# A change to a kernel

A Trainium2 kernel in Tile for eight cores. Each change is traced through the code before it is run; then its result is given, and at the end why.

## The inputs

From the reference program:

~~~python
kernel_name = 'mk_xattn_ffn_d1_seqx_r2_36c7b2'
~~~

The reference program's inputs, by name, type and shape, before any split over the cores:

~~~text
x: bfloat16 [32, 100, 512]
ctx_1024: bfloat16 [32, 722, 512]
L0_xattn_WQ: bfloat16 [512, 512]
L0_xattn_WK: bfloat16 [512, 512]
L0_xattn_WV: bfloat16 [512, 512]
L0_xattn_Wfc: bfloat16 [512, 512]
L0_xattn_bfc: bfloat16 [512]
L0_ffn_gate_w: bfloat16 [16, 512]
L0_ffn_Wg: bfloat16 [16, 1024, 512]
L0_ffn_Wu: bfloat16 [16, 1024, 512]
L0_ffn_Wd: bfloat16 [16, 512, 1024]
L0_ffn_Ws_g: bfloat16 [1024, 512]
L0_ffn_Ws_u: bfloat16 [1024, 512]
L0_ffn_Ws_d: bfloat16 [512, 1024]
~~~

## The kernel

This version passes the check below.

~~~python
import concourse.bass as bass
import concourse.tile as tile
from concourse import mybir
from concourse.masks import make_identity
from concourse.replica_groups import get_cc_xor_peer_info
BF = mybir.dt.bfloat16
F32 = mybir.dt.float32
ALU = mybir.AluOpType
ACT = mybir.ActivationFunctionType
AX = mybir.AxisListType.X
P = 128
NB = 4
T = 100
D = 512
DC = D // P
H = 16
DK = 32
E = 16
EL = 2
F = 1024
FC = F // P
CAP = 12
NT = NB * T
R = 8
SL = NB * CAP
NEG = -1e30
GROUP = [list(range(8))]
SEGS = [(0, 0, 0, 12, 0), (1, 0, 12, 4, 0), (1, 1, 0, 8, 4), (2, 1, 8, 8, 0), (2, 2, 0, 4, 8), (3, 2, 4, 12, 0)]
BLOCKS = {0: [0], 1: [0, 1], 2: [1, 2], 3: [2]}
def input_shard_spec():
    ax = ("core_a", "core_b", "hbm")
    return {
        "x": (ax, None, None),
        "ctx_1024": (ax, None, None),
        "L0_ffn_Wg": (ax, None, None),
        "L0_ffn_Wu": (ax, None, None),
        "L0_ffn_Wd": (ax, None, None),
    }
def kernel(tc, ins, outs):
    nc = tc.nc
    out = outs[0]
    x, ctx = ins["x"], ins["ctx_1024"]
    from contextlib import ExitStack
    es = ExitStack()
    with es:
        cp = es.enter_context(tc.tile_pool(name="const", bufs=1))
        wp = es.enter_context(tc.tile_pool(name="wts", bufs=1))
        ap = es.enter_context(tc.tile_pool(name="acts", bufs=1))
        sp = es.enter_context(tc.tile_pool(name="small", bufs=4))
        tp = es.enter_context(tc.tile_pool(name="tmp", bufs=3))
        att = ExitStack()
        aw = att.enter_context(tc.tile_pool(name="att", bufs=1))
        at = att.enter_context(tc.tile_pool(name="attmp", bufs=2))
        pp = es.enter_context(tc.tile_pool(name="ps", bufs=3, space=bass.MemoryType.PSUM))
        def ps(tag, shape, dt=F32):
            return pp.tile(shape, dt, name="ps_" + tag, tag=tag, bufs={"s": 2, "t": 2, "m": 2, "d": 2}[tag])
        xt = aw.tile([T, NB, D], BF, name="xt")
        ct = aw.tile([T, NB, D], BF, name="ct")
        bfc = cp.tile([T, D], BF, name="bfc")
        gw = cp.tile([E, D], BF, name="gw")
        for g in range(2):
            bs = slice(2 * g, 2 * g + 2)
            nc.sync.dma_start(out=xt[:, bs, :], in_=x[bs, :, :].rearrange("b t d -> t b d"))
            nc.scalar.dma_start(out=ct[:, bs, :], in_=ctx[bs, 0:T, :].rearrange("b t d -> t b d"))
        def wload(name, src, rows, cols, wp=wp):
            t = wp.tile([P, cols // P, rows], BF, name=name)
            nc.sync.dma_start_transpose(out=t[:], in_=src)
            return t
        nc.scalar.dma_start(out=gw[:], in_=ins["L0_ffn_gate_w"][:, :])
        wk = aw.tile([P, DC, D], BF, name="wk")
        for g in range(2):
            os_ = slice(g * D // 2, (g + 1) * D // 2)
            nc.sync.dma_start_transpose(out=wk[:, :, os_], in_=ins["L0_xattn_WK"][os_, :])
        wq = wload("wq", ins["L0_xattn_WQ"][:, :], D, D, aw)
        wv = wload("wv", ins["L0_xattn_WV"][:, :], D, D, aw)
        nc.scalar.dma_start(out=bfc[:], in_=ins["L0_xattn_bfc"][:].unsqueeze(0).to_broadcast([T, D]))
        wfc = wload("wfc", ins["L0_xattn_Wfc"][:, :], D, D, aw)
        wsg = wload("wsg", ins["L0_ffn_Ws_g"][:, :], F, D)
        wsu = wload("wsu", ins["L0_ffn_Ws_u"][:, :], F, D)
        wsd = wload("wsd", ins["L0_ffn_Ws_d"][:, :], D, F)
        wg, wu, wd = [], [], []
        for e in range(EL):
            wg.append(wload("wg%d" % e, ins["L0_ffn_Wg"][e, :, :], F, D))
            wu.append(wload("wu%d" % e, ins["L0_ffn_Wu"][e, :, :], F, D))
        for e in range(EL):
            wd.append(wload("wd%d" % e, ins["L0_ffn_Wd"][e, :, :], D, F))
        zero = cp.tile([P, D], BF, name="zero")
        nc.vector.memset(zero[:].bitcast(F32), 0.0)
        ident = cp.tile([P, P], BF, name="ident")
        make_identity(nc, ident[:])
        mask = cp.tile([T, T], F32, name="mask")
        nc.gpsimd.memset(mask[:], 0.0)
        nc.gpsimd.affine_select(out=mask[:], in_=mask[:], compare_op=ALU.is_ge, fill=NEG, base=0,
                                pattern=[[-1, T]], channel_multiplier=1)
        nhalf = cp.tile([T, NB], F32, name="nhalf")
        nc.vector.memset(nhalf[:], -0.5)
        onesP = cp.tile([P, T], F32, name="onesP")
        nc.vector.memset(onesP[:], 1.0)
        def stats(src, mv):
            st = sp.tile([T, 6], F32, name="st")
            nc.vector.bn_stats(st[:], src)
            nc.vector.bn_aggr(mv, st[:])
        def rstd_of(var, r, n):
            nc.gpsimd.tensor_scalar(r, var, 1e-5, None, op0=ALU.add)
            nc.gpsimd.tensor_tensor(r, r, nhalf[:, :n], op=ALU.pow)
        man = ExitStack()
        man.enter_context(tc.manual_schedule(engines={mybir.EngineType.PE, mybir.EngineType.DVE, mybir.EngineType.Activation,
                                             mybir.EngineType.Pool}))
        kz = aw.tile([P, DC, 4, NT], BF, name="kz")
        for o in range(DC):
            (nc.vector if o < 2 else nc.gpsimd).memset(kz[:, o, :, :].bitcast(F32), 0.0)
        va = aw.tile([T, NB, H, DK + 1], BF, name="va")
        nc.gpsimd.memset(va[:, :, :, DK:DK + 1], 1.0)
        identf = cp.tile([P, P], F32, name="identf")
        make_identity(nc, identf[:])
        kT = aw.tile([P, DC, NT], BF, name="kT")
        qT = aw.tile([P, DC, NT], BF, name="qT")
        xT = aw.tile([P, DC, NT], BF, name="xT")
        cT = aw.tile([P, DC, NT], BF, name="cT")
        def warm(n, tag="s"):
            pz = ps(tag, [P, D])
            for _ in range(n):
                nc.tensor.matmul(pz[:], zero[:, 0:P], zero[:], start=True, stop=True)
        warm(8)
        for b in range(NB):
            pc = ps("t", [P, DC, T], BF)
            for c in range(DC):
                nc.tensor.transpose(pc[:, c, :], ct[:, b, c * P:(c + 1) * P], ident[:T, :T])
            nc.scalar.copy(cT[:, :, b * T:(b + 1) * T], pc[:])
        mv1 = cp.tile([T, NB, 2], F32, name="mv1")
        rs1 = []
        def kz_copy(o):
            for i in range(4):
                s = slice(32 * i, 32 * i + 32)
                nc.vector.tensor_copy(kz[s, o, i, :], kT[s, o, :])
        def stats1(g):
            for b in (2 * g, 2 * g + 1):
                stats(xt[:, b, :], mv1[:, b, :])
            r = sp.tile([T, 2], F32, name="rstd2")
            rstd_of(mv1[:, 2 * g:2 * g + 2, 1], r[:], 2)
            rs1.append(r)
        def norm1(b):
            xn = at.tile([T, H, DK], BF, name="xn" if b < 2 else "yn")[:].rearrange("p h k -> p (h k)")
            nc.vector.tensor_scalar(xn, xt[:, b, :], mv1[:, b, 0:1], rs1[b // 2][:, b % 2:b % 2 + 1],
                                    op0=ALU.subtract, op1=ALU.mult)
            return xn
        def tr1(b, xn):
            px = ps("t", [P, DC, T], BF)
            for c in range(DC):
                nc.tensor.transpose(px[:, c, :], xn[:, c * P:(c + 1) * P], ident[:T, :T])
            (nc.scalar.copy if b % 2 else nc.vector.tensor_copy)(xT[:, :, b * T:(b + 1) * T], px[:])
        pvs = {}
        def st_v(b, half):
            if half == 0:
                pvs[b] = ps("d", [T, D])
            pv = pvs[b]
            for c in (2 * half, 2 * half + 1):
                nc.tensor.matmul(pv[:], cT[:, c, b * T:(b + 1) * T], wv[:, c, :], start=c == 0, stop=c == DC - 1)
        def st_vc(b):
            nc.scalar.copy(va[:, b, :, 0:DK], pvs[b][:].rearrange("p (h k) -> p h k", k=DK))
        gwT = cp.tile([P, DC, E], F32, name="gwT")
        gsum = cp.tile([T, E], F32, name="gsum")
        pg = ps("d", [P, DC, E], BF)
        for c in range(DC):
            nc.tensor.transpose(pg[:, c, :], gw[:, c * P:(c + 1) * P], ident[:E, :E])
        stats1(0)
        stats1(1)
        nc.vector.tensor_copy(gwT[:], pg[:])
        xn = [norm1(b) for b in range(NB)]
        for o in range(DC):
            pk = ps("m", [P, NT])
            for c in range(DC):
                nc.tensor.matmul(pk[:], wk[:, c, o * P:(o + 1) * P], cT[:, c, :], start=c == 0, stop=c == DC - 1)
            nc.scalar.copy(kT[:, o, :], pk[:])
            if o in (1, 2):
                tr1(2 * o - 2, xn[2 * o - 2])
                tr1(2 * o - 1, xn[2 * o - 1])
        for o in range(DC):
            kz_copy(o)
        for o in range(DC):
            pq = ps("m", [P, NT])
            for c in range(DC):
                nc.tensor.matmul(pq[:], wq[:, c, o * P:(o + 1) * P], xT[:, c, :], start=c == 0, stop=c == DC - 1)
            nc.scalar.mul(qT[:, o, :], pq[:], DK ** -0.5)
        x1 = ap.tile([T, NB, D], F32, name="x1")
        for b in range(2):
            nc.gpsimd.tensor_tensor(x1[:, b, :], xt[:, b, :], bfc[:], op=ALU.add)
        jv = cp.tile([T, CAP], F32, name="jv")
        nc.gpsimd.iota(jv[:], pattern=[[1, CAP]], base=1, channel_multiplier=0, allow_small_or_imprecise_dtypes=True)
        wmat = ap.tile([T, NB, 2, EL, R, 16], BF, name="wmat")
        nc.gpsimd.memset(wmat[:].rearrange("p b k e r i -> p (b k e r i)").bitcast(F32), 0.0)
        hh = ap.tile([T, NB, D], BF, name="hh")
        hT = ap.tile([P, DC, NT], BF, name="hT")
        lg = ap.tile([T, NB, E], F32, name="lg")
        NU = 2 * NB
        pex, pTs, yns, yTs, zs, rsb = {}, {}, {}, {}, {}, {}
        sps, negs = {}, {}
        def st_s(j):
            b, o = divmod(j, 4)
            bs = slice(b * T, (b + 1) * T)
            s_ps = ps("s", [T, 4, T])
            if j >= 7:
                nc.tensor.matmul(s_ps[:], zero[:, 0:T], zero[:, 0:4 * T], start=True, stop=True)
            nc.tensor.matmul(s_ps[:], qT[:, o, bs], kz[:, o, :, bs], start=True, stop=True)
            sps[j] = s_ps
        def st_m(j):
            s_ps = sps.pop(j)
            nm = sp.tile([T, 4], F32, name="nm")
            neg = at.tile([T, 4, T], F32, name="neg", bufs=4)
            for i in range(4):
                nc.vector.tensor_tensor_reduce(neg[:, i, :], s_ps[:, i, :], mask[:], -1.0, 3e38, op0=ALU.add,
                                               op1=ALU.min, accum_out=nm[:, i:i + 1])
            if j < 4 * NB - 1:
                nc.gpsimd.tensor_tensor(neg[:], neg[:], nm[:].unsqueeze(2).to_broadcast([T, 4, T]), op=ALU.subtract)
            negs[j] = neg, nm
        def st_e(j):
            b, o = divmod(j, 4)
            if o == 0:
                pex[b] = at.tile([T, H, T], BF, name="pex")
            neg, nm = negs.pop(j)
            if j < 4 * NB - 1:
                nc.scalar.activation(pex[b][:, 4 * o:4 * o + 4, :], neg[:], ACT.Exp, scale=-1.0)
            else:
                for i in range(4):
                    nc.scalar.activation(pex[b][:, 4 * o + i, :], neg[:, i, :], ACT.Exp, bias=nm[:, i:i + 1], scale=-1.0)
        def st_b(b, g):
            if g == 0:
                pTs[b] = at.tile([T, H, T], BF, name="pT")
            pt = ps("t", [T, 8, T], BF)
            for h in range(8):
                nc.tensor.transpose(pt[:, h, :], pex[b][:, 8 * g + h, :], ident[:T, :T])
            (nc.scalar.copy if 2 * b + g < NU - 2 else nc.vector.tensor_copy)(pTs[b][:, 8 * g:8 * g + 8, :], pt[:])
        pys = {}
        def st_c(b, g):
            if g == 0:
                yns[b] = at.tile([T, H, DK], BF, name="yn")
            pys[b, g] = py = ps("m", [T, 8, DK + 1])
            for h in range(8):
                nc.tensor.matmul(py[:, h, :], pTs[b][:, 8 * g + h, :], va[:, b, 8 * g + h, :], start=True, stop=True)
        def st_cd(b, g):
            py = pys.pop((b, g))
            ri = sp.tile([T, 8], F32, name="ri")
            nc.vector.reciprocal(ri[:], py[:, :, DK])
            nc.vector.tensor_tensor(yns[b][:, 8 * g:8 * g + 8, :], py[:, :, 0:DK],
                                    ri[:].unsqueeze(2).to_broadcast([T, 8, DK]), op=ALU.mult)
        def st_d0(b, halves=(0, 1)):
            if halves[0] == 0:
                yTs[b] = ps("d", [P, DC, T], BF), at.tile([P, DC, T], BF, name="yT")
            pyT, yT = yTs[b]
            ynf = yns[b][:].rearrange("p h k -> p (h k)")
            cs = slice(2 * halves[0], 2 * halves[-1] + 2)
            for c in range(DC)[cs]:
                nc.tensor.transpose(pyT[:, c, :], ynf[:, c * P:(c + 1) * P], ident[:T, :T])
            nc.vector.tensor_copy(yT[:, cs, :], pyT[:, cs, :])
        def st_res(b, tag):
            rsb[b] = ps(tag, [T, D])
            nc.tensor.matmul(rsb[b][:], ident[:T, :T], xt[:, b, :], start=True, stop=False)
            nc.tensor.matmul(rsb[b][:], ident[:T, :T], bfc[:], start=False, stop=False)
        def st_fc(b):
            if b < 2:
                rsb[b] = ps("d", [T, D])
            for c in range(DC):
                nc.tensor.matmul(rsb[b][:], yTs[b][1][:, c, :], wfc[:, c, :], start=b < 2 and c == 0, stop=c == DC - 1)
        def st_x1(b):
            if b < 2:
                nc.vector.tensor_tensor(x1[:, b, :], rsb[b][:], x1[:, b, :], op=ALU.add)
            else:
                nc.scalar.copy(x1[:, b, :], rsb[b][:])
        mv2 = cp.tile([T, NB, 2], F32, name="mv2")
        r2 = cp.tile([T, NB], F32, name="r2")
        def st_stat(b):
            stats(x1[:, b, :] if b < 2 else rsb[b][:], mv2[:, b, :])
            rstd_of(mv2[:, b, 1:2], r2[:, b:b + 1], 1)
        nb2 = cp.tile([T, NB], F32, name="nb2")
        def st_nb(b):
            nc.gpsimd.tensor_scalar(nb2[:, b:b + 1], mv2[:, b, 0:1], r2[:, b:b + 1], -1.0, op0=ALU.mult, op1=ALU.mult)
        def st_ln(b):
            nc.scalar.activation(hh[:, b, :], x1[:, b, :], ACT.Identity, bias=nb2[:, b:b + 1], scale=r2[:, b:b + 1])
        def st_x1T(b, tag):
            pxT = ps(tag, [P, DC, T])
            for c in range(DC):
                nc.tensor.transpose(pxT[:, c, :], x1[:, b, c * P:(c + 1) * P], identf[:T, :T])
            zs[b] = at.tile([P, DC, T], F32, name="x1T", bufs=2)
            nc.scalar.copy(zs[b][:], pxT[:])
        def st_lg(b, tag):
            pgl = ps(tag, [T, E])
            for c in range(DC):
                nc.tensor.matmul(pgl[:], zs[b][:, c, :], gwT[:, c, :], start=c == 0, stop=c == DC - 1)
            rsb[b] = pgl
        def st_lgd(b):
            nc.vector.scalar_tensor_tensor(lg[:, b, :], gsum[:], mv2[:, b, 0:1], rsb[b][:], op0=ALU.mult, op1=ALU.subtract)
        def st_hT(b):
            ph = ps("t", [P, DC, T], BF)
            for c in range(DC):
                nc.tensor.transpose(ph[:, c, :], hh[:, b, c * P:(c + 1) * P], ident[:T, :T])
            nc.scalar.copy(hT[:, :, b * T:(b + 1) * T], ph[:])
        def st_gsum():
            pg = ps("d", [T, E])
            for c in range(DC):
                nc.tensor.matmul(pg[:], onesP[:], gwT[:, c, :], start=c == 0, stop=c == DC - 1)
            return pg
        hs = ap.tile([P, FC, NT], BF, name="hs")
        todo = [(pair, f, i) for pair in range(2) for f in range(FC) for i in range(2)]
        pend_a, pend_d, cur = [], [], {}
        def up_pe(n):
            for _ in range(min(n, len(todo))):
                pair, f, i = todo.pop(0)
                ts = slice(pair * 2 * T, pair * 2 * T + 2 * T)
                fs = slice(f * P, (f + 1) * P)
                if i == 0:
                    cur[0] = ps("sm"[f % 2], [P, 2, 2 * T])
                gu = cur[0]
                w = (wsg, wsu)[i]
                for c in range(DC):
                    nc.tensor.matmul(gu[:, i, :], w[:, c, fs], hT[:, c, ts], start=c == 0, stop=c == DC - 1)
                if i:
                    pend_a.append((hs[:, f, ts], gu))
        def up_act(n):
            for _ in range(min(n, len(pend_a))):
                dst, gu = pend_a.pop(0)
                ga = tp.tile([P, 2 * T], BF, name="gs", bufs=5)
                nc.scalar.activation(ga[:], gu[:, 0, :], ACT.Gelu)
                pend_d.append((dst, ga, gu))
        def up_dve(n):
            for _ in range(min(n, len(pend_d))):
                dst, ga, gu = pend_d.pop(0)
                nc.vector.tensor_tensor(dst, ga[:], gu[:, 1, :], op=ALU.mult)
        def up_pool(n):
            for _ in range(min(n, len(pend_a))):
                up_act(1)
                dst, ga, gu = pend_d.pop(0)
                ub = tp.tile([P, 2 * T], BF, name="ub", bufs=2)
                nc.scalar.copy(ub[:], gu[:, 1, :])
                nc.gpsimd.tensor_tensor(dst, ga[:], ub[:], op=ALU.mult)
        def up(n):
            for _ in range(n):
                up_pe(2)
                up_act(1)
                up_dve(1)
        st_s(0)
        for k in range(NU):
            b, odd = divmod(k, 2)
            st_s(2 * k + 1)
            st_m(2 * k)
            if k >= 1:
                st_e(2 * k - 1)
            if 1 <= k <= NB:
                st_vc(k - 1)
            if k < NB:
                st_v(k, 0)
            if k >= 5 and odd:
                st_d0(b - 2)
            if k >= 6 and not odd:
                st_x1(b - 3)
            if k < NU - 1:
                st_s(2 * k + 2)
            if k == 4:
                pgs = st_gsum()
            if k == 7:
                st_lg(0, "d")
            if k >= 2:
                st_c((k - 2) // 2, odd)
            if k < NB:
                st_v(k, 1)
            if k >= 3:
                st_cd((k - 3) // 2, (k - 3) % 2)
            if k >= 6 and not odd:
                st_x1T(b - 3, "d")
            st_m(2 * k + 1)
            if k == 4:
                nc.vector.tensor_copy(gsum[:], pgs[:])
            if k == 7:
                lg0 = sp.tile([T, E], F32, name="lg0", bufs=1)
                nc.vector.tensor_copy(lg0[:], rsb[0][:])
            st_e(2 * k)
            if k >= 1:
                st_b((k - 1) // 2, (k - 1) % 2)
            if k >= 5 and odd:
                st_fc(b - 2)
        st_e(2 * NU - 1)
        st_cd(2, 1)
        st_c(3, 0)
        st_x1(1)
        st_d0(2)
        st_b(3, 1)
        st_res(2, "s")
        st_cd(3, 0)
        st_x1T(1, "d")
        st_c(3, 1)
        st_cd(3, 1)
        st_fc(2)
        st_x1(2)
        st_d0(3)
        st_res(3, "t")
        st_stat(0)
        st_nb(0)
        st_stat(1)
        st_nb(1)
        st_stat(2)
        st_fc(3)
        st_x1(3)
        st_stat(3)
        st_x1T(2, "m")
        st_ln(0)
        rsb[0] = lg0
        st_lg(1, "m")
        st_x1T(3, "d")
        st_lg(2, "s")
        nc.vector.tensor_scalar(hh[:, 1, :], x1[:, 1, :], mv2[:, 1, 0:1], r2[:, 1:2], op0=ALU.subtract, op1=ALU.mult)
        st_hT(0)
        warm(2, "d")
        st_hT(1)
        st_lg(3, "d")
        st_lgd(0)
        st_lgd(1)
        st_lgd(2)
        st_lgd(3)
        up_pe(2)
        st_nb(2)
        st_nb(3)
        up_pe(2)
        nc.vector.tensor_tensor(lg[:], lg[:], r2[:].unsqueeze(2).to_broadcast([T, NB, E]), op=ALU.mult)
        m = sp.tile([T, NB], F32, name="m")
        nc.vector.tensor_reduce(m[:], lg[:], axis=AX, op=ALU.min)
        nc.vector.tensor_tensor(lg[:], lg[:], m[:].unsqueeze(2).to_broadcast([T, NB, E]), op=ALU.subtract)
        ex = ap.tile([T, NB, E], F32, name="ex")
        nc.scalar.activation(ex[:], lg[:], ACT.Exp, scale=-1.0)
        sm = sp.tile([T, NB], F32, name="sm")
        nc.vector.tensor_reduce(sm[:], ex[:], axis=AX, op=ALU.add)
        rs = sp.tile([T, NB], F32, name="rs")
        nc.vector.reciprocal(rs[:], sm[:])
        sc = ap.tile([T, NB, E], F32, name="sc")
        nc.vector.tensor_tensor(sc[:], ex[:], rs[:].unsqueeze(2).to_broadcast([T, NB, E]), op=ALU.mult)
        up_pe(2)
        NE = NB * E
        pst = ps("t", [NE, T])
        nc.tensor.transpose(pst[:], sc[:].rearrange("p b e -> p (b e)"), identf[:T, :T])
        up_pe(2)
        scT = ap.tile([NE, T], F32, name="scT")
        nc.vector.tensor_copy(scT[:], pst[:])
        m8a = sp.tile([NE, 8], F32, name="m8a")
        nc.vector.max(m8a[:], scT[:])
        sc2 = ap.tile([NE, T], F32, name="sc2")
        nc.vector.match_replace(sc2[:], m8a[:], scT[:], -1.0)
        up_pool(2)
        up_pe(4)
        st_ln(2)
        st_ln(3)
        up_pool(1)
        m8b = sp.tile([NE, 8], F32, name="m8b")
        nc.vector.max(m8b[:], sc2[:])
        maskT = ap.tile([NE, T], F32, name="maskT")
        nc.vector.tensor_scalar(maskT[:], scT[:], m8b[:, 3:4], None, op0=ALU.is_ge)
        posT = ap.tile([NE, T], F32, name="posT")
        nc.vector.tensor_tensor_scan(posT[:], onesP[:NB * E, :], maskT[:], 0.0, op0=ALU.mult, op1=ALU.add)
        mposT = ap.tile([NE, T], BF, name="mposT")
        nc.vector.tensor_tensor(mposT[:], posT[:], maskT[:], op=ALU.mult)
        pmp = ps("t", [T, NE], BF)
        nc.tensor.transpose(pmp[:], mposT[:], ident[:NE, :NE])
        st_hT(2)
        up_pe(2)
        up_pool(1)
        st_hT(3)
        oh = ap.tile([T, NB, E, CAP], BF, name="oh")
        snd = ap.tile([P, R, EL, DC, NB, CAP], BF, name="snd")
        rcv = ap.tile([P, R, EL, DC, SL], BF, name="rcv")
        for b in range(NB):
            nc.vector.tensor_tensor(oh[:, b, :, :], pmp[:, b * E:(b + 1) * E].unsqueeze(2).to_broadcast([T, E, CAP]),
                                    jv[:].unsqueeze(1).to_broadcast([T, E, CAP]), op=ALU.is_equal)
        for b in range(NB):
            for c2 in range(2):
                pd = ps("td"[c2], [P, 2, E * CAP])
                for c in range(2):
                    cc_ = 2 * c2 + c
                    nc.tensor.matmul(pd[:, c, :], hh[:, b, cc_ * P:(cc_ + 1) * P],
                                     oh[:, b, :, :].rearrange("p e j -> p (e j)"), start=True, stop=True)
                dst = snd[:, :, :, 2 * c2:2 * c2 + 2, b, :].rearrange("p s e c j -> p c (s e) j")
                src = pd[:].rearrange("p c (s j) -> p c s j", j=CAP)
                if c2 or b == 3:
                    nc.scalar.copy(dst, src)
                else:
                    nc.vector.tensor_copy(dst, src)
            if b % 2:
                up_pe(2)
        up_act(2)
        up_dve(2)
        att.close()
        fp = es.enter_context(tc.tile_pool(name="ffn", bufs=1))
        flat = rcv[:].rearrange("p r e c s -> p r (e c s)")
        with tc.collective(replica_groups=GROUP, shared_outs=[flat], sems=1) as cc:
            (sem0,) = cc.sems
            cc.remote_dma_broadcast_einops(flat, snd[:].rearrange("p r e c b j -> p r (e c b j)"),
                                           remote_sem=sem0, rearrange="R p S f -> S p R f")
            wT = ap.tile([P, EL, 6, T], BF, name="wT")
            blk = {}
            n = 0
            for b in range(NB):
                for kk, k in enumerate(BLOCKS[b]):
                    blk[(b, k)] = n
                    n += 1
            for (b, k, i0, ni, j0) in SEGS:
                kk = BLOCKS[b].index(k)
                for e in range(EL):
                    nc.gpsimd.tensor_tensor(
                        wmat[:, b, kk, e, :, i0:i0 + ni],
                        oh[:, b, :, j0:j0 + ni].rearrange("p (r e) j -> p e r j", e=EL)[:, e, :, :],
                        sc[:, b, :].rearrange("p (r e) -> p e r", e=EL)[:, e, :].unsqueeze(2).to_broadcast([T, R, ni]),
                        op=ALU.mult)
            up_act(4)
            up_dve(4)
            up(2 * FC)
            assert not todo and not pend_a and not pend_d
            for e in range(EL):
                pw = ps("t", [P, 6, T], BF)
                for (b, k), n in blk.items():
                    kk = BLOCKS[b].index(k)
                    nc.tensor.transpose(pw[:, n, :], wmat[:, b, kk, e, :, :].rearrange("p r i -> p (r i)"), ident[:T, :T])
                nc.vector.tensor_copy(wT[:, e, :, :], pw[:])
            man.close()
            cc.wait_inc(sem0, 16, acquire=[rcv[:]])
        eos = [fp.tile([P, EL, D], BF, name="eos%d" % k) for k in range(3)]
        eor = [fp.tile([P, EL, D], BF, name="eor%d" % k) for k in range(3)]
        pieces = [(0, 0, D), (1, 0, D), (2, 0, 256), (2, 256, D), (3, 0, 256), (3, 256, D)]
        fin = [fp.tile([T, hi - lo], BF, name="fin%d_%d" % (b, lo)) for b, lo, hi in pieces]
        gat = [fp.tile([T, R, hi - lo], BF, name="gat%d_%d" % (b, lo)) for b, lo, hi in pieces]
        shared = [t[:] for t in eor] + [t[:] for t in gat]
        with tc.collective(replica_groups=GROUP, shared_outs=shared, sems=4 + len(pieces)) as cc:
            sem = list(cc.sems)
            def expert_up(e, k0, k1):
                nk = k1 - k0
                n = R * 16 * nk
                for f in range(FC):
                    fs = slice(f * P, (f + 1) * P)
                    g_ps, u_ps = ps("s", [P, n]), ps("m", [P, n])
                    for o_ps, w in ((g_ps, wg[e]), (u_ps, wu[e])):
                        for c in range(DC):
                            nc.tensor.matmul(o_ps[:], w[:, c, fs], rcv[:, :, e, c, 16 * k0:16 * k1],
                                             start=c == 0, stop=c == DC - 1)
                    ga = tp.tile([P, NT], BF, name="ga")
                    nc.scalar.activation(ga[:, :n], g_ps[:], ACT.Gelu)
                    nc.vector.tensor_tensor(
                        he[e][:, f, k0:k1, :, :].rearrange("p k r i -> p r k i"),
                        ga[:, :n].rearrange("p (r k i) -> p r k i", r=R, k=nk),
                        u_ps[:].rearrange("p (r k i) -> p r k i", r=R, k=nk), op=ALU.mult)
            def shared_down(b, po, cols):
                for f in range(FC):
                    nc.tensor.matmul(po[:, cols], hs[:, f, b * T:(b + 1) * T], wsd[:, f, cols], start=f == 0,
                                     stop=b < 2 and f == FC - 1)
            he = [fp.tile([P, FC, 3, R, 16], BF, name="he%d" % e) for e in range(EL)]
            def shared(b):
                po = ps("d", [T, D])
                shared_down(b, po, slice(0, D))
                nc.vector.tensor_tensor(x1[:, b, :], po[:], x1[:, b, :], op=ALU.add)
            def expert_down(k):
                for e in range(EL):
                    pe2 = ps("t", [P, D])
                    for f in range(FC):
                        nc.tensor.matmul(pe2[:], he[e][:, f, k, :, :].rearrange("p r i -> p (r i)"), wd[e][:, f, :],
                                         start=f == 0, stop=f == FC - 1)
                    if e:
                        nc.scalar.copy(eos[k][:, e, :], pe2[:])
                    else:
                        nc.vector.tensor_copy(eos[k][:, e, :], pe2[:])
                cc.remote_dma_broadcast_einops(
                    eor[k][:].rearrange("p e d -> p (e d)"), eos[k][:].rearrange("p e d -> p (e d)"),
                    remote_sem=sem[k], rearrange="R (S p) f -> S (R p) f")
                cc.wait_inc(sem[k], 16, acquire=[eor[k][:]])
            ov = out.rearrange("(r b) t d -> b t r d", b=NB)
            pos = {}
            def combine(q):
                b, cols = pieces[q][0], slice(*pieces[q][1:])
                if b < 2:
                    pos[q] = ps("d", [T, D])
                last = (BLOCKS[b][-1], EL - 1)
                first = (BLOCKS[b][0], 0)
                for k in BLOCKS[b]:
                    for e in range(EL):
                        nc.tensor.matmul(pos[q][:, cols], wT[:, e, blk[(b, k)], :], eor[k][:, e, cols],
                                         start=b < 2 and (k, e) == first, stop=(k, e) == last)
                nc.vector.tensor_tensor(fin[q][:], pos[q][:, cols], x1[:, b, cols], op=ALU.add)
                peers = [get_cc_xor_peer_info(r, xor_bit=r) for r in range(1, R)]
                total = sum(bin(p.peer_dma_mask).count("1") for p in peers)
                for arm in tc.SwitchCoreId([mybir.EngineType.Pool, mybir.EngineType.SP, mybir.EngineType.Activation], n=128):
                    r = arm.logical % R
                    if r:
                        peer = get_cc_xor_peer_info(arm.logical, xor_bit=r)
                        cc.remote_dma(gat[q][:, r, :], fin[q][:], remote_sem=sem[3 + q], pid=peer.peer_pid,
                                      routing_id=peer.peer_routing_id, dma_engine_mask=peer.peer_dma_mask, local_sem=sem[-1])
                        if q == len(fin) - 1:
                            cc.wait_inc(sem[-1], len(fin) * bin(peer.peer_dma_mask).count("1"),
                                        acquire_for_writing=[f[:] for f in fin], block_collective=True)
                    else:
                        nc.scalar.dma_start(out=ov[b][:, 0, cols], in_=fin[q][:])
                        cc.wait_inc(sem[3 + q], total, acquire=[gat[q][:]])
                        nc.sync.dma_start(out=ov[b][:, 1:R, cols], in_=gat[q][:, 1:R, :])
            shared(0)
            for e in range(EL):
                expert_up(e, 0, 2)
            expert_down(0)
            expert_down(1)
            shared(1)
            expert_up(0, 2, 3)
            combine(0)
            combine(1)
            expert_up(1, 2, 3)
            expert_down(2)
            man2 = ExitStack()
            man2.enter_context(tc.manual_schedule(engines={mybir.EngineType.PE, mybir.EngineType.DVE}))
            for q, tag in zip(range(2, 6), "smdm"):
                pos[q] = ps(tag, [T, D])
                shared_down(pieces[q][0], pos[q], slice(*pieces[q][1:]))
                if q == 3:
                    combine(2)
                if q >= 3:
                    combine(q)
            man2.close()
~~~

## The check

Each version is built for the chip and then run in the instruction-level simulator with its race detector on. The run must end, and the outputs must be finite and agree with the reference within bounds. A version can fail by a data race, a semaphore race, a deadlock, NaN or inf, wrong values, a read of memory that it has not written, or a refusal by the build. The simulator fills memory that was never written with NaN and refuses most reads of bytes that still belong to an earlier tile. Tile gives a tile its slot at its first write; tiles of one tag take their slots in the order in which the code first writes them, while other ready work may be reordered; a deadlock over slots is found when the kernel is built.

## Change 1, to the kernel above

~~~diff
--- before.py
+++ after.py
@@ -183,7 +183,7 @@
                 nc.tensor.matmul(pq[:], wq[:, c, o * P:(o + 1) * P], xT[:, c, :], start=c == 0, stop=c == DC - 1)
             nc.scalar.mul(qT[:, o, :], pq[:], DK ** -0.5)
         x1 = ap.tile([T, NB, D], F32, name="x1")
-        for b in range(2):
+        for b in range(NB):
             nc.gpsimd.tensor_tensor(x1[:, b, :], xt[:, b, :], bfc[:], op=ALU.add)
         jv = cp.tile([T, CAP], F32, name="jv")
         nc.gpsimd.iota(jv[:], pattern=[[1, CAP]], base=1, channel_multiplier=0, allow_small_or_imprecise_dtypes=True)
@@ -252,24 +252,16 @@
             for c in range(DC)[cs]:
                 nc.tensor.transpose(pyT[:, c, :], ynf[:, c * P:(c + 1) * P], ident[:T, :T])
             nc.vector.tensor_copy(yT[:, cs, :], pyT[:, cs, :])
-        def st_res(b, tag):
+        def st_fc(b, tag="d"):
             rsb[b] = ps(tag, [T, D])
-            nc.tensor.matmul(rsb[b][:], ident[:T, :T], xt[:, b, :], start=True, stop=False)
-            nc.tensor.matmul(rsb[b][:], ident[:T, :T], bfc[:], start=False, stop=False)
-        def st_fc(b):
-            if b < 2:
-                rsb[b] = ps("d", [T, D])
-            for c in range(DC):
-                nc.tensor.matmul(rsb[b][:], yTs[b][1][:, c, :], wfc[:, c, :], start=b < 2 and c == 0, stop=c == DC - 1)
+            for c in range(DC):
+                nc.tensor.matmul(rsb[b][:], yTs[b][1][:, c, :], wfc[:, c, :], start=c == 0, stop=c == DC - 1)
         def st_x1(b):
-            if b < 2:
-                nc.vector.tensor_tensor(x1[:, b, :], rsb[b][:], x1[:, b, :], op=ALU.add)
-            else:
-                nc.scalar.copy(x1[:, b, :], rsb[b][:])
+            nc.vector.tensor_tensor(x1[:, b, :], rsb[b][:], x1[:, b, :], op=ALU.add)
         mv2 = cp.tile([T, NB, 2], F32, name="mv2")
         r2 = cp.tile([T, NB], F32, name="r2")
         def st_stat(b):
-            stats(x1[:, b, :] if b < 2 else rsb[b][:], mv2[:, b, :])
+            stats(x1[:, b, :], mv2[:, b, :])
             rstd_of(mv2[:, b, 1:2], r2[:, b:b + 1], 1)
         nb2 = cp.tile([T, NB], F32, name="nb2")
         def st_nb(b):
@@ -383,34 +375,32 @@
         st_x1(1)
         st_d0(2)
         st_b(3, 1)
-        st_res(2, "s")
         st_cd(3, 0)
         st_x1T(1, "d")
         st_c(3, 1)
+        st_fc(2, "s")
         st_cd(3, 1)
-        st_fc(2)
         st_x1(2)
         st_d0(3)
-        st_res(3, "t")
+        st_lg(1, "m")
         st_stat(0)
         st_nb(0)
         st_stat(1)
         st_nb(1)
+        st_fc(3, "t")
+        st_x1T(2, "m")
+        st_x1(3)
+        st_ln(0)
         st_stat(2)
-        st_fc(3)
-        st_x1(3)
+        st_x1T(3, "d")
         st_stat(3)
-        st_x1T(2, "m")
-        st_ln(0)
-        rsb[0] = lg0
-        st_lg(1, "m")
-        st_x1T(3, "d")
         st_lg(2, "s")
         nc.vector.tensor_scalar(hh[:, 1, :], x1[:, 1, :], mv2[:, 1, 0:1], r2[:, 1:2], op0=ALU.subtract, op1=ALU.mult)
         st_hT(0)
         warm(2, "d")
         st_hT(1)
         st_lg(3, "d")
+        rsb[0] = lg0
         st_lgd(0)
         st_lgd(1)
         st_lgd(2)
@@ -480,8 +470,7 @@
                     nc.scalar.copy(dst, src)
                 else:
                     nc.vector.tensor_copy(dst, src)
-            if b % 2:
-                up_pe(2)
+            up_pe(1)
         up_act(2)
         up_dve(2)
         att.close()
~~~

### Trace

1. The diff, hunk by hunk.
   - Hunk 1: the Pool residual add `x1[:, b, :] = xt + bfc` runs for four blocks instead of two.
   - Hunk 2: `st_res` is gone. `st_fc(b, tag="d")` always allocates and starts its own group, `st_x1` always adds on DVE, and `st_stat` reads `x1` in SBUF.
   - Hunk 3: the tail is reordered. `st_fc(2, "s")`, `st_lg(1, "m")`, `st_fc(3, "t")`, `st_x1T(2, "m")` and `st_x1T(3, "d")` change place, and `rsb[0] = lg0` comes later.
   - Hunk 4: in the dispatch loop, `if b % 2: up_pe(2)` becomes `up_pe(1)` in every trip. It touches PSUM tags s and m.

2. Are `x1[:, 2, :]` and `x1[:, 3, :]` written before they are read? The Pool add covers b = 0..3 with `xt` and `bfc`, both DMA-loaded. All operands are SBUF, so Pool may do it. `st_x1(2)` and `st_x1(3)` then add the PSUM product. Previously x, bfc and the product were summed in PSUM by identity matmuls, so the value is the same up to rounding. Closed by `for b in range(NB):`.

3. Are the accumulation groups sound? `st_fc` has `start=c == 0` and `stop=c == DC - 1` over four matmuls in its own bank. The Trainium skill's PSUM page says that the first matmul with the flag clears the bits over its bank and quadrants. One group lives in each such bank, so nothing else is cleared.

4. Does `rsb` get overwritten too early? `st_lg(1, "m")` rebinds `rsb[1]` after `st_x1(1)`, which was its last reader of the old tile. `st_lg(2, "s")` rebinds `rsb[2]` after `st_x1(2)`. `st_stat` no longer touches `rsb`. `rsb[0] = lg0` still stands before `st_lgd(0)`. All four `st_lgd` calls read logits.

5. Tail slots, with two slots per tag.
   - Tag s: s(14), s(15), fc(2), lg(2). fc(2) follows `st_m(14)` and lg(2) follows `st_m(15)`, both already issued on DVE.
   - Tag m: c(2,1), c(3,0), c(3,1), lg(1), x1T(2). lg(1) takes c(3,0)'s slot after `st_cd(3, 0)`, and x1T(2) takes c(3,1)'s after `st_cd(3, 1)`.
   - Tag t: b(3,0), b(3,1), fc(3), hT(0), hT(1). hT(1) follows `st_x1(3)`, the only reader of fc(3).
   - Tag d: fc(1), yT(2), x1T(1), yT(3), x1T(3), warm, lg(3). Each predecessor's copy precedes it in the code.
   - SBUF tag x1T: zs[3] reuses zs[1], read by `st_lg(1, "m")`, which is earlier on PE.

   No cycle appears in the tail.

6. Statistics: `stats(x1[:, b, :], ...)` takes 512 F32 elements in SBUF, as blocks 0 and 1 already did. `st_stat(2)` and `st_stat(3)` follow `st_x1(2)` and `st_x1(3)` on DVE, and `st_nb(2)` and `st_nb(3)` follow both on Pool. The order closes it.

7. Hunk 4: how far has `todo` advanced before the loop? Its items run pair, then f, then i. The calls before the loop take 2 + 2 + 2 + 2 + 4 + 2 = 14 items, which are pair 0, f = 0..6, both i. `up_pool(2)`, `up_pool(1)` and `up_pool(1)` retire f = 0, 1, 2, 3. So `pend_a` holds f = 4, 5, 6. With `cur[0] = ps("sm"[f % 2], ...)`, f = 4 and f = 6 hold both slots of tag s, f = 5 holds one slot of m, and the other m slot, last held by f = 3, is free or being freed.

8. The loop by hand, new version.
   - b = 0: item 14, f = 7, i = 0 takes the m slot of f = 3, whose readers were issued by the last `up_pool(1)`.
   - b = 1: item 15, f = 7, i = 1 writes the same tile and appends it to `pend_a`.
   - b = 2: item 16 is pair 1, f = 0, i = 0. It needs a new tile of tag s, namely the slot of pair 0, f = 4.
   - b = 3: item 17, i = 1, follows after the b = 3 dispatch matmuls.

9. Who frees the slot of f = 4? Its readers are `nc.scalar.activation(ga[:], gu[:, 0, :], ACT.Gelu)` and the DVE multiply on `gu[:, 1, :]`. Both come from `up_act(2)` and `up_dve(2)`, which stand after the whole loop. Nothing in the loop calls either.

10. Could ACT reach that Gelu while PE stands at item 16? The region is under `tc.manual_schedule` with PE, DVE, Activation and Pool, closed only at `man.close()` later, so these four engines keep the written order. ACT must first do the b = 3 copies: `if c2 or b == 3: nc.scalar.copy(dst, src)` sends both of them to ACT. They read `pd`, written by the b = 3 matmuls, which stand on PE after item 16. PE waits for the Gelu and multiply of f = 4, the Gelu waits for the b = 3 copies, and the copies wait for the b = 3 matmuls behind item 16. That is a closed ring.

11. Did the old placement have the same ring? There b = 1 took items 14 and 15, and b = 3 took 16 and 17 after the b = 3 `pd` matmuls. PE then waited at item 16 with those matmuls already issued, so the ACT copies and the Gelu of f = 4 could proceed. The moved call alone closes the ring.

12. Could another s slot free up? The other is held by f = 6, which comes later still in `pend_a` and waits for `up_act(4)`, further down. No schedule that keeps the written order on PE and ACT escapes.

13. Weighing: hunks 1 to 3 trace clean in values, slots and names. Hunk 4 puts the first s tile of pair 1 one trip too early, before the matmuls on which its own slot's release depends. This is certain under the manual order and would surface while slots are assigned at build, before any value is computed. The forecast is a deadlock. The remaining doubt is whether the manual schedule holds these engines strictly to the written order.

Verdict before the run: it deadlocks (chance of passing: 5 in 100).

### Result

The version deadlocked.

~~~text
concourse.bass_interp.DeadlockException: Deadlock detected!
Tile ps_s_1064 (needed by I-1065, InstMatmult from kernel.py::307) is waiting for a slot of tag 's' of pool 'ps' (bufs=2); all of that tag's slots are held by ps_s_1004, ps_s_963.
If the tiles on a line above must be live at the same time, raise bufs= for their tag or give some of them another tag.
Core 0, ins I-1066, InstMatmult from kernel.py::307 deadlocked waiting for instruction I-1065, InstMatmult from kernel.py::307 to start in instruction I-1066
Core 0, ins I-1067, InstMatmult from kernel.py::307 deadlocked waiting for instruction I-1066, InstMatmult from kernel.py::307 to start in instruction I-1067
Core 0, ins I-1070, InstMatmult from kernel.py::465 deadlocked waiting for instruction I-1068, InstMatmult from kernel.py::307 to start in instruction I-1070
Core 0, ins I-1071, InstMatmult from kernel.py::465 deadlocked waiting for instruction I-1070, InstMatmult from kernel.py::465 to start in instruction I-1071
Core 0, ins I-1072, InstTensorCopy from kernel.py::470 deadlocked waiting for instruction I-1070, InstMatmult from kernel.py::465 to complete in instruction I-1072
Core 0, ins I-1072, InstTensorCopy from kernel.py::470 deadlocked waiting for instruction I-1071, InstMatmult from kernel.py::465 to complete in instruction I-1072
Core 0, ins I-1074, InstMatmult from kernel.py::465 deadlocked waiting for instruction I-1071, InstMatmult from kernel.py::465 to start in instruction I-1074
Core 0, ins I-1076, InstTensorCopy from kernel.py::470 deadlocked waiting for instruction I-1074, InstMatmult from /
~~~

## Trying a fix

Steps 8 to 10 found this fault. ps_s_1064, first written by I-1065 at line 307, is item 16's tile. ps_s_963 and ps_s_1004 are those of f = 4 and 6. I-1070 and I-1071 are b = 3 matmuls, and I-1072 at line 470 is the waiting ACT copy.

~~~diff
--- before.py
+++ after.py
@@ -471,5 +471,5 @@
                 else:
                     nc.vector.tensor_copy(dst, src)
-            up_pe(1)
+            up_pe((1, 1, 0, 2)[b])
         up_act(2)
         up_dve(2)
~~~

Items 14 and 15 stay one per trip in b = 0 and 1, on the m slot that f = 3 gave up. Items 16 and 17 follow the b = 3 matmuls, so ACT can finish its copies and then run the Gelu of f = 4, which with its multiply frees the s slot. The total stays four, and up_act(4) finds the same list. The remaining risk is a fault in the reordered tail that the build deadlock hid, but its slots and values trace clean. Chance of passing: 94 in 100.

The patched version passed the check.

The run confirms that the build now finds slots throughout and that the outputs agree in the simulator; it was not run on a chip. The patch cures the fault. It keeps one item per trip at b = 0 and b = 1, and gives up the item at b = 2, so no shared up-projection matmul stands between the b = 2 and b = 3 dispatch matmuls. The run tested hunks 1 to 3 only together.

## Why change 1 failed

Deciding rule, from the code and the message: under a manual schedule, a new tile's slot must not depend on a reader of the slot's earlier tile that waits, through the engines' written order, for work placed behind the new tile's first write.

Before the change, `if b % 2:` with `up_pe(2)` kept the first s tile of pair 1 behind the last dispatch matmuls, and so protected these lines.

On a chip. The build stops while the instructions are being ordered, so no program exists and nothing reaches a chip.

The trace in hindsight. The forecast was right. Steps 7 to 10 decided it, and they hold. Step 13's remaining doubt, whether the manual schedule holds the written order, is settled by the message for PE, where later matmuls wait for earlier ones. For ACT it follows from the deadlock itself, since the printed message breaks off before the Gelu. Step 11 is borne out by the patched version, which returns items 16 and 17 to their old place and leaves item 14 one trip earlier. That version keeps hunks 1 to 3, so its pass shows that the three hunks together meet the check.

To carry over. When the first write of a new tile is moved earlier in a manually ordered stretch, count the tiles of its tag already taken, name the earlier tile whose slot it needs, and check that the readers of that earlier tile do not wait, through the engines' written order, for work that now stands behind the moved write.
